# A change to a kernel

A Trainium2 kernel in raw Bass for eight cores. Each change is traced through the code before it is run; then its result is given, and at the end why.

## The inputs

From the reference program:

~~~python
kernel_name = 'mk_recurrent_d1_jaxref_2048_30f04d'
~~~

The reference program's inputs, by name, type and shape, before any split over the cores:

~~~text
L0_attn_x: float32 [8, 2048, 2048]
L0_attn_Wq: float32 [2048, 2048]
L0_attn_Wk: float32 [512, 2048]
L0_attn_Wv: float32 [512, 2048]
L0_attn_Wo: float32 [2048, 2048]
L0_attn_q_norm_w: float32 [128]
L0_attn_k_norm_w: float32 [128]
L0_attn_Wrq: float32 [384, 2048]
L0_attn_Wrk: float32 [384, 2048]
L0_attn_graph_scale: float32 [12]
L0_ffn_gate_w: float32 [5632, 2048]
L0_ffn_up_w: float32 [5632, 2048]
L0_ffn_down_w: float32 [2048, 5632]
L0_ffn_gate_s: float32 [5632]
L0_ffn_up_s: float32 [5632]
L0_ffn_down_s: float32 [2048]
~~~

## The kernel

This version passes the check below. Parts that the changes do not touch are left out, as marked.

~~~python
import numpy as np
import ml_dtypes
from contextlib import ExitStack
import concourse.bass as bass
import concourse.mybir as mybir
from concourse.bass_utils import run_bass_kernel_spmd
F32 = mybir.dt.float32
BF16 = mybir.dt.bfloat16
AF = mybir.ActivationFunctionType
ALU = mybir.AluOpType
AX = mybir.AxisListType
S = 2048
E = 2048
NH = 16
NKV = 4
NGH = 12
INTER = 5632
NIC = INTER // 128
NEC = E // 128
NTT = S // 128
NG = 4
EPS_LN = 1e-5
EPS_RMS = 1e-6
INV_SQRT_D = float(1.0 / np.sqrt(128.0))
BMARGIN2 = 0.012
KB = 1024
NSLOT = 6
PIECE = 2048
P_K, P_Q, P_R, P_F = 0, 4, 20, 26
P_O = P_F + 2 * 132
N_PIECE = P_O
NKU = 8
NCF = 1 + 1 + 3 + 12 + 2 * NIC
NQK = NKU + 32
NUNIT = NQK + 12
NPAIR = NQK // 2
NSTEP = NIC
NROW = NIC // 2
PRODUCTS = ("A11", "S1", "S2", "S5", "A22", "S7", "S6")
NGO = 8
NXW = 8
AHEAD = 5
NOS = 8
NVS = 8
VLAG = 3
NQUAD = 16 * (1 + 2 + 3 + 4)
VSUM_G = 2
def _ap(h, off, dims):
    return bass.AP(h, off, dims)
def group_of(p):
    return (1, 0, 2, 3)[p]
def quads_before(p, h):
    return 16 * sum(group_of(pp) + 1 for pp in range(p)) + h * (group_of(p) + 1)
def vector_summed(g, i):
    return g >= VSUM_G and i < g
def vector_quads_before(p, h):
    return sum(16 * group_of(pp) for pp in range(p) if group_of(pp) >= VSUM_G) + (
        h * group_of(p) if group_of(p) >= VSUM_G else 0)
def vector_heads_before(p, h):
    return sum(16 for pp in range(p) if group_of(pp) >= VSUM_G) + (
        h if group_of(p) >= VSUM_G else 0)
def vector_read(k):
    for p in range(NG):
        n = 16 * (group_of(p) + 1)
        if k < n:
            h, i = divmod(k, group_of(p) + 1)
            return vector_quads_before(p, h) + i if vector_summed(group_of(p), i) else None
        k -= n
def fill_range(p, q):
    if p == 0:
        return 0, 0
    n = 16 * (group_of(p) + 1)
    return 64 * q // n, 64 * (q + 1) // n
def fill_tile(p, q):
    a, b = fill_range(p, q)
    return 16 * (p - 1) + b // 4 - 1 if b > a and b % 4 == 0 else None
def build_program():
    nc = bass.Bass("TRN2", target_bir_lowering=False)
    def dram(name, shape, dt, kind="ExternalInput"):
        return nc.dram_tensor(name, shape, dt, kind=kind)
# ... lines 81 to 107 left out
    with ExitStack() as L0:
        sbuf = lambda n, sh, dt: L0.enter_context(nc.sbuf_tensor(n, sh, dt))
        sem = lambda n: L0.enter_context(nc.semaphore(n))
# ... lines 111 to 181 left out
        with ExitStack() as PA:
            tp = PA.enter_context(nc.psum_tensor("tp", [128, 2 * E], BF16))
            vps = PA.enter_context(nc.psum_tensor("vps", [128, 2 * 512], F32))
        with ExitStack() as PB:
            ups = PB.enter_context(nc.psum_tensor("u_ps", [128, 2 * 1024], F32))
            sps = PB.enter_context(nc.psum_tensor("u_sum", [128, 1024], F32))
            rps = PB.enter_context(nc.psum_tensor("u_rot", [128, 1024], F32))
        with ExitStack() as PC:
            fps = PC.enter_context(nc.psum_tensor("f_ps", [128, 4096], F32))
        with ExitStack() as PD:
            dps = PD.enter_context(nc.psum_tensor("d_ps", [128, 4096], F32))
        with ExitStack() as PE_:
            sc = PE_.enter_context(nc.psum_tensor("sc", [128, 4 * 512], F32))
            ops = PE_.enter_context(nc.psum_tensor("o_ps", [128, 2 * 512], F32))
            sms = PE_.enter_context(nc.psum_tensor("sm_ps", [128, 512], F32))
            wps = PE_.enter_context(nc.psum_tensor("w_ps", [128, 512], F32))
        with ExitStack() as PF:
            fin = PF.enter_context(nc.psum_tensor("fin", [128, 4096], F32))
# ... lines 200 to 220 left out
        def ring_ap(i, a, n):
            o = (i % NSLOT) * PIECE + a
            return ring[:, o:o + n]
        def piece_loaded(eng, i):
            eng.wait_ge(ringL[i % NSLOT], 16 * (i // NSLOT + 1))
# ... lines 226 to 251 left out
        def o_slot(i):
            return (i % NOS) * PIECE
        def o_loaded(eng, i):
            eng.wait_ge(oL[i % NOS], 16 * (i // NOS + 1))
        def o_used(eng, i):
            ge, hq = i // 4, i % 4
            if ge >= 12 and ge < 15:
                eng.wait_ge((oT if hq == 3 else oW), (4 if hq == 3 else 12) * ge + 4 * (hq % 3) + 4)
            elif hq == 3:
                eng.wait_ge(oT, 4 * (ge + 1))
            else:
                eng.wait_ge(oW, 3 * (4 * ge + 3) + hq + 1)
        def unit(u):
            if u < NKU:
                return "k", u // 2, u % 2
            if u < NQK:
                return "q", (u - NKU) // 2, u % 2
            return "r", (u - NQK) // 2, u % 2
        def value_slot(t):
            o = t % 4 * 512
            return vst[t % NVS // 4][:, o:o + 512]
        def hidden(ic, a, n):
            if ic < 8:
                return xn[:, ic * S + 1024 + a:ic * S + 1024 + a + n]
            if ic < 24:
                return xn[:, 8 * S + (ic - 8) * 1024 + a:8 * S + (ic - 8) * 1024 + a + n]
            return hfm2[:, (ic - 24) * 1024 + a:(ic - 24) * 1024 + a + n]
        def step_pieces(n):
            half, m = n // NSTEP, n % NSTEP
            return P_F + 132 * half + 2 * m, P_F + 132 * half + 2 * m + 1
        def step_set(n):
            return (n + n // NSTEP) % 2
        def x_quadrant(t, e, stride=S):
            return [[NEC * S, 128], [stride, 8], [1, 512]], 8 * e * S + 512 * t
        def xsum(i):
            return (xs1, xs1, xs1, xs2, xs2)[i][:, (0, 1, 2, 0, 1)[i] * 4096:
                                                ((0, 1, 2, 0, 1)[i] + 1) * 4096]
        def product_weights(n, k, ec):
            pc0, pc1 = step_pieces(n)
            w = step_set(n)
            c = ec * 128
            return {"A11": lambda: ring_ap(pc0, c, 128),
                    "A22": lambda: ring_ap(pc1, 1024 + c, 128),
                    "S1": lambda: w1[w][:, c:c + 128],
                    "S5": lambda: w52[w][:, c:c + 128],
                    "S2": lambda: w52[w][:, 1024 + c:1024 + c + 128],
                    "S6": lambda: w67[w][:, c:c + 128],
                    "S7": lambda: w67[w][:, 1024 + c:1024 + c + 128]}[PRODUCTS[k]]()
        def product_tokens(k, ec):
            name = PRODUCTS[k]
            if name == "S2":
                return xn[:, ec * S:ec * S + 512]
            if name == "S5":
                return xn[:, ec * S + 512:ec * S + 1024]
            i = {"S1": 0, "A11": 1, "A22": 2, "S6": 3, "S7": 4}[name]
            return xsum(i)[:, ec * 512:(ec + 1) * 512]
        def kv_of(h):
            return h // 4
        def load_q(eng, p, half):
            eng.dma_start(
                out=qg[half][:, :],
                in_=_ap(spq_h, (group_of(p) * NH + 8 * half) * 128 * 512,
                        [[512, 128], [128 * 512, 8], [1, 512]]),
            ).then_inc(qL[half], 16)
# ... lines 316 to 331 left out
        with nc.Block("main") as block:
            @block.gpsimd
            def _(gpsimd):
                def load_wv(i):
                    gpsimd.dma_start(
                        out=wvs[:, i * PIECE:(i + 1) * PIECE],
                        in_=_ap(wv_h, i * 128 * PIECE, [[PIECE, 128], [1, PIECE]]),
                    ).then_inc(wvL[i], 16)
                def load_piece(i):
                    src, j = piece_source(i)
                    gpsimd.dma_start(
                        out=ring_ap(i, 0, PIECE),
                        in_=_ap(src, j * 128 * PIECE, [[PIECE, 128], [1, PIECE]]),
                    ).then_inc(ringL[i % NSLOT], 16)
# ... lines 346 to 351 left out
                for i in range(NSLOT, N_PIECE):
                    piece_used(gpsimd, i - NSLOT)
                    load_piece(i)
                    if P_F <= i < P_F + 80 and i % 5 == P_F % 5:
                        o = (i - P_F) // 5 * 128 * PIECE
                        gpsimd.dma_start(
# ... lines 358 to 370 left out
            def _(sync):
                def store_v(t):
                    sync.wait_ge(vE, t + 1)
                    sync.dma_start(
                        out=_ap(spv_h, t * 512, [[NTT * 512, 128], [1, 512]]),
                        in_=value_slot(t),
                    ).then_inc(vS[t % NVS], 16)
                def load_x(t):
                    sync.dma_start(
                        out=xt[:, (t % 4) * E:(t % 4 + 1) * E],
                        in_=_ap(x_h, t * 128 * E, [[E, 128], [1, E]]),
                    ).then_inc(xL[t % 4], 16)
# ... lines 383 to 444 left out
                def store_g(n):
                    hh, e, t = n // 32, n // 8 % 4, n % 8
                    sync.wait_ge(gE, n + 1)
                    sync.dma_start(
                        out=_ap(spg_h, (hh * 8 + t) * 128 * E + e * 512, [[E, 128], [1, 512]]),
                        in_=gout[:, (n % NGO) * 512:(n % NGO + 1) * 512],
                    ).then_inc(gS[n % NGO], 16)
                def load_downs(half):
                    sync.wait_ge(fH, NIC * (half + 1))
                    sync.dma_start(out=downs_b[:, :], in_=_ap(downs_h, 0, [[0, 128], [1, E]])
                                   ).then_inc(iD, 16)
                def load_x_quadrant(out, t, e):
                    sync.dma_start(
                        out=out,
                        in_=_ap(xnh_h, 8 * e * 1024 + 512 * t,
                                [[NEC * 1024, 128], [1024, 8], [1, 512]]),
                    ).then_inc(xnL, 16)
# ... lines 462 to 488 left out
                def store_y(i):
                    e, t = i // 4 % 4, group_of(i // 16) * 4 + i % 4
                    s = i % NXW
                    sync.wait_ge(oY, i + 1)
                    sync.dma_start(
                        out=_ap(y_h, t * 128 * E + e * 512, [[E, 128], [1, 512]]),
                        in_=xw[:, s * 512:(s + 1) * 512],
                    ).then_inc(yS[s], 16)
                    if i + AHEAD < 64:
                        load_w(i + AHEAD)
# ... lines 499 to 502 left out
                for p in range(NG):
                    n = group_of(p) + 1
                    for q in range(16 * n):
                        if q == 0 and p >= 1:
                            sync.wait_ge(eQ, quads_before(p, 0))
                            load_q(sync, p, 1)
                            if p + 1 < NG:
                                load_rq(sync, p + 1)
                        if q == 8 * n and p + 1 < NG:
                            sync.wait_ge(eQ, quads_before(p, 8))
                            load_q(sync, p + 1, 0)
                        i = fill_tile(p, q)
                        if i is not None:
                            store_y(i)
                for i in range(48, 64):
# ... lines 518 to 521 left out
            def _(tensor):
                tensor.wait_ge(iI, 16)
                def transposes(t):
                    tensor.wait_ge(aX, t + 1)
                    if t >= 2:
                        tensor.wait_ge(aE, t - 1)
                    for j in range(NEC):
                        mm = tensor.transpose(
                            tp[:, (t % 2) * E + j * 128:(t % 2) * E + (j + 1) * 128],
                            xnt[:, (t % 2) * E + j * 128:(t % 2) * E + (j + 1) * 128],
                            ident)
                    mm.then_inc(aT, 1)
                def value(t):
# ... lines 535 to 537 left out
                    for ec in range(NEC):
                        if t == 0 and ec % 4 == 0:
                            tensor.wait_ge(wvL[ec // 4], 16)
                        mm = tensor.matmul(
# ... lines 542 to 552 left out
                def sums(v):
                    po = (v % 2) * 1024
                    tensor.wait_ge(uSq, v + 1)
                    if v >= 1:
                        tensor.wait_ge(uLn, v)
                    else:
                        tensor.wait_ge(vE, NTT)
                    for q in range(2):
                        mm = tensor.matmul(
                            sps[:, q * 512:(q + 1) * 512], onesm,
                            usq[:, po + q * 512:po + (q + 1) * 512], start=True, stop=True)
                    mm.then_inc(uSm, 1)
                def norm_pair(w):
                    tensor.wait_ge(uN, 2 * w + 2)
                    if w >= 1:
                        tensor.wait_ge(uX, w)
                    else:
                        tensor.wait_ge(vE, NTT)
                    for c in range(4):
                        mm = tensor.matmul(
                            rps[32 * c:32 * c + 32, 0:512], onesm[:, 0:32],
                            usq2[:, c * 512:(c + 1) * 512], start=True, stop=True)
                    mm.then_inc(uNS, 1)
                def norm_relation(v):
                    po = (v % 2) * 1024
                    tensor.wait_ge(uSq, v + 1)
                    tensor.wait_ge(uX, NPAIR + v - NQK)
                    for q in range(2):
                        mm = tensor.matmul(
                            rps[:, q * 512:(q + 1) * 512], blkm,
                            usq[:, po + q * 512:po + (q + 1) * 512], start=True, stop=True)
                    mm.then_inc(uNS, 1)
                for u in range(NUNIT):
# ... lines 586 to 592 left out
                    for ec in range(NEC):
# ... lines 594 to 600 left out
                        if ec == NEC - 1:
                            mm.then_inc(uM, 1)
                        if ec == 2 and u % 2 == 1 and 3 <= u < NQK + 2:
                            norm_pair((u - 3) // 2)
                        if ec == 2 and u >= NQK + 2:
                            norm_relation(u - 2)
                        if ec == 3 and 1 <= u <= NQK:
                            sums(u - 1)
                for half in range(2):
                    fb = P_F + 132 * half
                    for m in range(NSTEP):
                        n = NSTEP * half + m
                        row, up = n // 2, n % 2
                        for k in range(7):
                            if k == 0:
# ... lines 616 to 618 left out
                                if m >= 2:
                                    tensor.wait_ge((fSi, fH)[up], 2 * row)
                                elif half == 0 and m == 0:
                                    tensor.wait_ge(uH, NUNIT)
                                elif half == 0:
# ... lines 624 to 642 left out
                            for ec in range(8):
# ... lines 644 to 647 left out
                                if ec == 7:
                                    mm.then_inc(fP, 1)
                                if n == 0 and k < 2 and ec == 3:
                                    norm_relation(NUNIT - 2 + k)
                    for e in range(4):
# ... lines 653 to 717 left out
                def weighted_values(p, h, i, k):
# ... lines 719 to 722 left out
                    for c in range(4):
                        if i == 0 and c == 0:
                            if x < 2:
                                tensor.wait_ge(dV, 56 + 4 + x + 1)
# ... lines 727 to 741 left out
                    if vector_summed(g, i):
                        mm.then_inc(eQ, 1)
                        return
                    first = i == g if g >= VSUM_G else i == 0
                    if first:
                        if x == 0:
# ... lines 748 to 750 left out
                    for c in range(4):
                        n0 = 128 * c if i == g else 0
                        off = slot + ((0, 512, 1024, 1280)[c] if i == g else 512 * c)
                        mm = tensor.matmul(
                            sms[:, n0:512], onesm, pt[:, off:off + 512 - n0],
                            start=(first and c == 0),
                            stop=(i == g and c == 3 and g < VSUM_G))
                    mm.then_inc(eQ, 1)
                def vector_sums(p, h):
                    x = 16 * p + h
                    tensor.wait_ge(eHl, vector_heads_before(p, h) + 1)
                    for w in range(2):
                        mm = tensor.matmul(
                            sms[:, :], onesm,
                            hilo[:, (x % 2) * 1024 + w * 512:(x % 2) * 1024 + (w + 1) * 512],
                            start=False, stop=(w == 1))
                    mm.then_inc(eSm, 1)
                def project(p, e, t, hq, out):
                    i = 16 * p + e * 4 + hq
                    if t == 0:
                        o_loaded(tensor, i)
                    if e == 0 and t == 0:
                        tensor.wait_ge(eNo, 16 * p + 4 * hq + 4)
                    for hi in range(4):
# ... lines 775 to 781 left out
                tensor.wait_ge(kL, 16 * 50)
                pending = None
                unsummed = None
                k = 0
                for p in range(NG):
                    n_i = group_of(p) + 1
                    tensor.wait_ge(rL[p % 2], 16 * 12 * (p // 2 + 1))
                    for h in range(NH):
                        if h % 8 == 0:
                            tensor.wait_ge(qL[h // 8], 16 * (p + 1))
                        for i in range(n_i):
                            scores(p, h, i, k)
                            if unsummed is not None:
                                vector_sums(*unsummed)
                                unsummed = None
                            if pending is not None:
                                weighted_values(*pending)
                                if (pending[2] == group_of(pending[0])
                                        and group_of(pending[0]) >= VSUM_G):
                                    unsummed = pending[:2]
                            pending = (p, h, i, k)
                            k += 1
                            for w in range(*fill_range(p, h * n_i + i)):
                                n = 16 * (p - 1) + w // 4
                                if w % 4 == 0:
                                    if n == 0:
                                        tensor.wait_ge(dV, 64)
                                    else:
                                        tensor.wait_ge(oV, n)
                                project(p - 1, w // 16, w // 4 % 4, w % 4, wps[:, :])
                weighted_values(*pending)
                vector_sums(NG - 1, NH - 1)
                for e in range(4):
# ... lines 815 to 817 left out
                    for hq, t in order:
                        if hq == 0:
                            if e == 0 and t % 2 == 0:
                                tensor.wait_ge(eEx, 2 * (NQUAD - 1) + t // 2 + 1)
                            elif e == 1 and t < 2:
                                tensor.wait_ge(eNo, 63 + t)
                            elif e == 1:
# ... lines 825 to 830 left out
            def _(scalar):
                scalar.wait_ge(cst, 1)
                def evac_v(t):
                    scalar.wait_ge(vM, t + 1)
                    if t >= NVS:
                        scalar.wait_ge(vS[t % NVS], 16 * (t // NVS))
                    scalar.copy(value_slot(t), vps[:, (t % 2) * 512:(t % 2 + 1) * 512]).then_inc(vE, 1)
                def evac_t(t):
                    scalar.wait_ge(aT, t + 1)
                    scalar.copy(
                        _ap(xn, t * 128, [[NEC * S, 128], [S, NEC], [1, 128]]),
                        _ap(tp, (t % 2) * E, [[2 * E, 128], [128, NEC], [1, 128]]),
                    ).then_inc(aE, 1)
                def inverse_std(t):
                    o = (t % 4) * 32
                    scalar.wait_ge(aS, t + 1)
                    scalar.activation(lnst[:, o + 26:o + 27], lnst[:, o + 25:o + 26], AF.Ln,
                                      bias=EPS_LN)
                    scalar.drain()
                    scalar.activation(lnst[:, o + 27:o + 28], lnst[:, o + 26:o + 27], AF.Exp,
                                      scale=-0.5).then_inc(aR, 1)
# ... lines 852 to 862 left out
                for u in range(NUNIT):
# ... lines 864 to 876 left out
                    scalar.activation(uln[:, :], sps[:, :], AF.Ln, bias=EPS_RMS,
                                      scale=1.0 / 128.0).then_inc(uLn, 1)
                    scalar.drain()
                    if u >= 2:
                        scalar.wait_ge(uH, u - 1)
# ... lines 882 to 888 left out
                def bounds():
                    scalar.wait_ge(bD, 1)
                    scalar.activation(maxq2[:, :], maxq2[:, :], AF.Ln, bias=1e-30)
                    scalar.activation(kvm[:, :], kvm[:, :], AF.Ln, bias=1e-30)
                    scalar.wait_ge(bL, 32)
                    scalar.activation(rbc[:, :], rbc[:, :], AF.Ln, bias=1e-30).then_inc(bN, 1)
                    scalar.wait_ge(bP, 1)
                    scalar.activation(maxq2[:, :], maxq2[:, :], AF.Exp, scale=0.5, bias=BMARGIN2)
                    scalar.activation(rb12[:, :], rb12[:, :], AF.Exp, scale=0.5,
                                      bias=BMARGIN2).then_inc(bN, 1)
# ... lines 899 to 927 left out
                for half in range(2):
                    for m in range(NSTEP):
                        n = NSTEP * half + m
                        row, up = n // 2, n % 2
                        if half == 1 and m == 0:
                            scalar.wait_ge(dV, 32)
                        scalar.wait_ge(fP, 7 * n + 1)
# ... lines 935 to 969 left out
                def log_sum(x):
                    so = (x % 2) * 512
                    p, h = x // 16, x % 16
                    if group_of(p) >= VSUM_G:
                        scalar.wait_ge(eSm, vector_heads_before(p, h) + 1)
                    else:
                        scalar.wait_ge(eQ, quads_before(p, h + 1))
                    if x >= 2:
                        scalar.wait_ge(eNo, x - 1)
                    scalar.activation(rcp[:, so:so + 512], sms[:, :], AF.Ln).then_inc(eSc, 1)
                def inverse_sum(x):
                    so = (x % 2) * 512
                    scalar.drain()
                    scalar.activation(rcp[:, so:so + 512], rcp[:, so:so + 512], AF.Exp,
                                      scale=-1.0).then_inc(eRc, 1)
                scalar.wait_ge(bB, 1)
                k = 0
                last = None
                for p in range(NG):
                    g = group_of(p)
                    for h in range(NH):
                        col = 4 * h + g
                        for i in range(g + 1):
                            for a in range(2):
                                scalar.wait_ge(eC, 2 * k + a + 1)
                                if k >= 3:
                                    scalar.wait_ge(eQ, k - 2)
                                    n = vector_read(k - 3)
                                    if n is not None and a == 0:
                                        scalar.wait_ge(eAc, n + 1)
                                lo, n = 0, 1024
# ... lines 1001 to 1007 left out
                            k += 1
                            if last is not None and i == (1 if g >= VSUM_G else 0):
                                log_sum(last)
                            if last is not None and i == min(1, g):
                                inverse_sum(last)
                        last = 16 * p + h
                log_sum(last)
                inverse_sum(last)
            @block.vector
            def _(vector):
# ... lines 1018 to 1020 left out
                def constants():
                    vector.wait_ge(iL, 16)
                    vector.tensor_scalar(qnw_eff[:, :], qnw, INV_SQRT_D, None, ALU.mult)
                    vector.tensor_scalar(gs_half[:, :], gs_cols[:, 0:1], 0.5, None, ALU.mult)
                    vector.scalar_tensor_tensor(gsb[:, :], cf[:, 5:17], -1.0, cf[:, 5:17],
                                                ALU.mult, ALU.max)
                def stats(t):
                    o = (t % 4) * 32
                    vector.wait_ge(xL[t % 4], 16 * (t // 4 + 1))
                    for c in range(4):
                        vector.bn_stats(
                            lnst[:, o + 6 * c:o + 6 * c + 6],
                            xt[:, (t % 4) * E + c * 512:(t % 4) * E + (c + 1) * 512])
                    vector.drain()
                    vector.bn_aggr(lnst[:, o + 24:o + 26], lnst[:, o:o + 24]).then_inc(aS, 1)
                def layer_norm(t):
                    o = (t % 4) * 32
                    vector.wait_ge(aR, t + 1)
                    if t >= 2:
                        vector.wait_ge(aT, t - 1)
                    vector.drain()
                    vector.tensor_scalar(
                        xnt[:, (t % 2) * E:(t % 2 + 1) * E], xt[:, (t % 4) * E:(t % 4 + 1) * E],
                        lnst[:, o + 24:o + 25], lnst[:, o + 27:o + 28],
                        ALU.subtract, ALU.mult).then_inc(aX, 1)
# ... lines 1046 to 1053 left out
                def pair_max(w):
                    vector.wait_ge(uNS, w + 1)
                    col = 16 + w if w < NKV else w - NKV
                    vector.reduce_max(mst[:, col:col + 1], rps[:, 0:512], AX.X).then_inc(uX, 1)
                def relation_max(v):
                    r = v - NQK
                    vector.wait_ge(uNS, NPAIR + r + 1)
                    vector.reduce_max(rst[:, r:r + 1], rps[:, :], AX.X).then_inc(uX, 1)
                def x_part(t, e):
                    return _ap(xn, 8 * e * S + 512 * t, [[NEC * S, 128], [S, 8], [1, 512]])
                def x_sum_out(i):
                    t, o = (xs1, xs1, xs1, xs2, xs2)[i], (0, 1, 2, 0, 1)[i] * 4096
                    return _ap(t, o, [[t.shape[1], 128], [512, 8], [1, 512]])
                def first_x_sum(i):
# ... lines 1068 to 1071 left out
                    a, b, op = ((x_part(0, 0), x_part(1, 1), ALU.add),
                                (x_part(1, 0), x_part(1, 1), ALU.subtract),
                                (x_part(0, 1), x_part(0, 0), ALU.subtract),
                                (x_part(0, 0), x_part(1, 0), ALU.add),
                                None)[i] or (None, None, None)
                    if i < 4:
                        v = vector.tensor_tensor(x_sum_out(i), a, b, op)
                    else:
                        v = vector.scalar_tensor_tensor(x_sum_out(4), x_part(0, 1), -1.0,
                                                        x_part(1, 1), ALU.mult, ALU.subtract)
                        v.then_inc(fX, 1)
                def second_x_sums():
                    vector.wait_ge(xnL, 64)
                    vector.tensor_tensor(x_sum_out(0), x_part(0, 0), x_part(1, 0), ALU.add)
                    vector.tensor_tensor(x_sum_out(1), x_sum_out(3), x_part(1, 0), ALU.subtract)
                    vector.tensor_tensor(x_sum_out(2), x_sum_out(4), x_part(0, 0), ALU.subtract)
                    vector.drain()
                    vector.tensor_tensor(x_sum_out(3), x_part(0, 0), x_sum_out(3), ALU.add)
                    vector.scalar_tensor_tensor(x_sum_out(4), x_sum_out(4), -1.0,
                                                x_part(1, 0), ALU.mult,
                                                ALU.subtract).then_inc(fX, 1)
                def weight_sums(n):
                    pc0, pc1 = step_pieces(n)
                    w = step_set(n)
                    piece_loaded(vector, pc0)
                    piece_loaded(vector, pc1)
                    if n == 1:
                        for i in range(2):
                            vector.wait_ge(rS[i], 16 * 8)
                    if n in (NSTEP, NSTEP + 1):
                        vector.wait_ge(fP, 7 * NSTEP)
                    elif n >= 2:
                        vector.wait_ge(fP, 7 * (n - 1))
                    if n == NSTEP + 1:
                        for i in range(NGO):
                            vector.wait_ge(gS[i], 16 * (32 // NGO))
                    o0, o1 = (pc0 % NSLOT) * PIECE, (pc1 % NSLOT) * PIECE
                    vector.tensor_tensor(w1[w][:, :], ring[:, o0:o0 + 1024],
                                         ring[:, o1 + 1024:o1 + 2048], ALU.add).then_inc(fW, 1)
                    rows = [[NSLOT * PIECE, 128], [o1 - o0, 2], [1, 1024]]
                    vector.tensor_tensor(
                        _ap(w52[w], 0, [[2048, 128], [1024, 2], [1, 1024]]),
                        _ap(ring, o0, rows), _ap(ring, o0 + 1024, rows),
                        ALU.add).then_inc(fW, 1)
                    vector.tensor_tensor(w67[w][:, :], ring[:, o1:o1 + 2048],
                                         ring[:, o0:o0 + 2048], ALU.subtract).then_inc(fW, 1)
                def combine(n):
                    row, up = n // 2, n % 2
                    bank = lambda b: fps[:, 2048 * up + b * 512:2048 * up + (b + 1) * 512]
                    p1, q1 = snap[:, 0:512], snap[:, 512:1024]
                    if n == NSTEP:
                        for i in range(NGO):
                            vector.wait_ge(gS[i], 16 * (32 // NGO))
                    def hidden_rows(a):
                        ic = row % NROW + NROW * a
                        vector.wait_ge(fSi, 2 * row + a + 1)
                        vector.drain()
                        vector.scalar_tensor_tensor(
                            hidden(ic, 0, 1024), fps[:, 2048 + 1024 * a:3072 + 1024 * a],
                            ups_c[:, ic:ic + 1], sg[:, a * 1024:(a + 1) * 1024],
                            ALU.mult, ALU.mult).then_inc(fH, 1)
                    vector.wait_ge(fA, 3 * n + 2)
                    vector.tensor_tensor(snap2[:, :], snap1[:, :], p1, ALU.add)
                    vector.wait_ge(fA, 3 * n + 3)
                    vector.drain()
                    vector.tensor_tensor(snap2[:, :], snap2[:, :], q1, ALU.subtract)
                    vector.wait_ge(fP, 7 * n + 4)
                    vector.tensor_tensor(snap1[:, :], snap1[:, :], bank(1), ALU.subtract)
                    vector.wait_ge(fP, 7 * n + 5)
                    vector.drain()
                    vector.tensor_tensor(snap1[:, :], snap1[:, :], bank(2), ALU.add)
                    vector.drain()
                    vector.tensor_tensor(fps[:, 2048 * up + 512:2048 * up + 1536],
                                         fps[:, 2048 * up + 512:2048 * up + 1536],
                                         snap[:, :], ALU.add).then_inc(fC, 1)
                    vector.wait_ge(fP, 7 * n + 6)
                    vector.tensor_tensor(bank(0), bank(0), snap1[:, :], ALU.add).then_inc(fC, 1)
                    if up:
                        hidden_rows(0)
                    vector.wait_ge(fP, 7 * n + 7)
                    vector.tensor_tensor(bank(3), bank(3), snap2[:, :], ALU.add).then_inc(fC, 1)
                    if up:
                        hidden_rows(1)
                vector.wait_ge(csL, 32)
                for u in range(NUNIT):
                    kind, oc, hh = unit(u)
                    po = (u % 2) * 1024
                    if u % 2 == 0 and 2 <= u <= NQK:
                        pair_max(u // 2 - 1)
                    if NQK + 1 <= u < NUNIT - 1:
                        relation_max(u - 1)
                    pv = ups[:, po:po + 1024]
                    if kind == "r":
                        r = u - NQK
                        ro = (r % 2) * 2048
                        vector.wait_ge(uSq, u + 1)
                        if r >= 2:
                            vector.wait_ge(rS[r % 2], 16 * r_stores(r - 2))
                        if oc % 3 == 0:
                            if oc < 3:
                                vector.tensor_copy(rout[:, ro + 1024:ro + 2048], pv)
                            else:
                                vector.tensor_scalar(rout[:, ro + 1024:ro + 2048], pv,
                                                     gs_half[:, 0:1], None, ALU.mult)
                        if oc < 3:
                            gc = gs_half[:, 0:1] if oc == 0 else gs_cols[:, oc:oc + 1]
                            vector.tensor_scalar(rout[:, ro:ro + 1024], pv, gc, None,
                                                 ALU.mult).then_inc(uH, 1)
                        else:
                            vector.tensor_copy(rout[:, ro:ro + 1024], pv).then_inc(uH, 1)
                        if r < 5:
                            first_x_sum(r)
                        continue
                    vector.wait_ge(uRs, u + 1)
                    if u >= 2:
                        vector.wait_ge(uN, u - 1)
                    w = qnw_eff[:, 0:1] if kind == "q" else knw
                    vector.scalar_tensor_tensor(
                        uhat[:, po:po + 1024], pv, w, urs[:, po:po + 1024],
                        ALU.mult, ALU.mult).then_inc(uH, 1)
                    vector.drain()
                    vector.tensor_tensor(ut2[:, :], uhat[:, po:po + 1024],
                                         cosf[:, hh * 1024:(hh + 1) * 1024], ALU.mult)
                    vector.tensor_tensor(ut1[0:64, :], uhat[64:128, po:po + 1024],
                                         sinf[64:128, hh * 1024:(hh + 1) * 1024], ALU.mult)
                    vector.tensor_tensor(ut1[64:128, :], uhat[0:64, po:po + 1024],
                                         sinf[0:64, hh * 1024:(hh + 1) * 1024], ALU.mult)
                    if u >= 4:
                        vector.wait_ge(uS[u % 4], 16 * (u // 4))
                    if u < 2:
                        for t in range(NTT - NVS + 4 + 2 * u, NTT - NVS + 6 + 2 * u):
                            vector.wait_ge(vS[t % NVS], 16 * (NTT // NVS))
                    vector.drain()
                    vector.tensor_tensor(uout[:, (u % 4) * 1024:(u % 4 + 1) * 1024],
                                         ut1[:, :], ut2[:, :], ALU.add).then_inc(uO, 1)
                for i in range(4):
                    vector.wait_ge(uS[i], 16 * 10)
                    vector.wait_ge(vS[i], 16 * (NTT // NVS))
                weight_sums(0)
                vector.wait_ge(uM, 2 * (P_F - 1) + 1)
                vector.tensor_copy(x_part(1, 0), x_part(1, 1)).then_inc(fX, 1)
                relation_max(NUNIT - 2)
                relation_max(NUNIT - 1)
                vector.wait_ge(xnS, 16)
                def bounds():
                    vector.drain()
                    vector.tensor_tensor(
                        rm[:, :], _ap(rst, 0, [[12, 128], [2, 6]]), _ap(rst, 1, [[12, 128], [2, 6]]),
                        ALU.max).then_inc(bA, 1)
                    vector.wait_ge(bL, 32)
                    vector.tensor_tensor(
                        _ap(kv2, 0, [[8, 128], [4, 2], [1, 4]]),
                        _ap(mrb, 16, [[80, 128], [40, 2], [1, 4]]),
                        _ap(mrb, 36, [[80, 128], [40, 2], [1, 4]]), ALU.max)
                    vector.tensor_copy(_ap(maxq2, 0, [[64, 128], [4, 16], [1, 4]]),
                                       _ap(mrb, 0, [[80, 128], [1, 16], [20, 4]]))
                    vector.drain()
                    vector.tensor_tensor(kvm[:, :], kv2[:, 0:4], kv2[:, 4:8],
                                         ALU.max).then_inc(bD, 1)
                    vector.wait_ge(bN, 1)
                    vector.tensor_tensor(
                        _ap(maxq2, 0, [[64, 128], [16, 4], [1, 16]]),
                        _ap(maxq2, 0, [[64, 128], [16, 4], [1, 16]]),
                        _ap(kvm, 0, [[4, 128], [1, 4], [0, 16]]), ALU.add)
                    vector.tensor_tensor(
                        _ap(rb12, 0, [[12, 128], [1, 4], [4, 3]]),
                        _ap(rbc, 0, [[24, 128], [6, 4], [1, 3]]),
                        _ap(rbc, 3, [[24, 128], [6, 4], [1, 3]]), ALU.add).then_inc(bP, 1)
                    vector.wait_ge(bN, 2)
                    vector.tensor_tensor(rb12[:, :], rb12[:, :], gsb[:, :], ALU.mult)
                    vector.tensor_scalar(bneg[:, 48:64], maxq2[:, 48:64], -1.0, None, ALU.mult)
                    vector.drain()
                    vector.scalar_tensor_tensor(
                        _ap(bneg, 0, [[64, 128], [4, 12], [1, 4]]),
                        _ap(maxq2, 0, [[64, 128], [4, 12], [1, 4]]), -1.0,
                        _ap(rb12, 0, [[12, 128], [1, 12], [0, 4]]),
                        ALU.mult, ALU.subtract).then_inc(bB, 1)
                for half in range(2):
                    for m in range(NSTEP):
                        if m + 1 < NSTEP:
                            weight_sums(NSTEP * half + m + 1)
                        combine(NSTEP * half + m)
                    if half == 0:
                        bounds()
                    vector.wait_ge(iD, 16 * (half + 1))
                    for n in range(32 * half, 32 * half + 32):
                        e, t = n // 8 % 4, n % 8
                        if n == 16:
                            second_x_sums()
                        if n == 24:
                            weight_sums(NSTEP)
                        vector.wait_ge(dT, n + 1)
                        if n >= 2:
                            vector.wait_ge(gE, n - 1)
                        vector.tensor_tensor(
                            dtmp[:, (n % 2) * 512:(n % 2 + 1) * 512],
                            dps[:, t * 512:(t + 1) * 512],
                            downs_b[:, e * 512:(e + 1) * 512], ALU.mult).then_inc(dV, 1)
                def add_quad(k, i):
                    po = (k % 3) * 2048
                    if i == 0:
                        vector.wait_ge(eEx, 2 * k + 2)
                        vector.tensor_tensor(acc[:, :], pt[:, po:po + 1024],
                                             pt[:, po + 1024:po + 2048],
                                             ALU.add).then_inc(eAc, 1)
                        return
                    for a in range(2):
                        vector.wait_ge(eEx, 2 * k + a + 1)
                        vector.drain()
                        v = vector.tensor_tensor(
                            acc[:, :], acc[:, :],
                            pt[:, po + a * 1024:po + (a + 1) * 1024], ALU.add)
                    v.then_inc(eAc, 1)
                def split_sum(p, h):
                    x = 16 * p + h
                    n = vector_heads_before(p, h)
                    ho = (x % 2) * 1024
                    vector.drain()
                    vector.tensor_tensor(acc[:, 0:512], acc[:, 0:512], acc[:, 512:1024], ALU.add)
                    if n >= 2:
                        vector.wait_ge(eSm, n - 1)
                    vector.drain()
                    vector.tensor_copy(hilo[:, ho:ho + 512], acc[:, 0:512])
                    vector.drain()
                    vector.tensor_tensor(hilo[:, ho + 512:ho + 1024], acc[:, 0:512],
                                         hilo[:, ho:ho + 512], ALU.subtract).then_inc(eHl, 1)
                def normalise(x):
                    p, h = x // 16, x % 16
                    so = (x % 2) * 512
                    oo = (p % 2) * NH * 512 + h * 512
                    vector.wait_ge(eRc, x + 1)
                    if p >= 2 and h == 0:
                        vector.wait_ge(oT, 16 * (p - 1))
                    vector.tensor_tensor(ob[:, oo:oo + 512], ops[:, so:so + 512],
                                         rcp[:, so:so + 512], ALU.mult).then_inc(eNo, 1)
                def output(i, acc):
                    s = i % NXW
                    vector.wait_ge(oT, i + 1)
                    vector.wait_ge(wL[s], 32 * (i // NXW + 1))
                    vector.tensor_tensor(
                        wtmp[:, (i % 2) * 512:(i % 2 + 1) * 512], acc,
                        gw[:, s * 512:(s + 1) * 512], ALU.mult).then_inc(oV, 1)
                    vector.drain()
                    vector.tensor_tensor(
                        xw[:, s * 512:(s + 1) * 512],
                        wtmp[:, (i % 2) * 512:(i % 2 + 1) * 512],
                        xw[:, s * 512:(s + 1) * 512], ALU.add).then_inc(oY, 1)
                k = 0
                last = None
                for p in range(NG):
                    g = group_of(p)
                    for h in range(NH):
                        for i in range(g + 1):
                            if vector_summed(g, i):
                                add_quad(k, i)
                            if i == g:
                                po = (k % 3) * 2048
                                for a in range(2):
                                    vector.wait_ge(eEx, 2 * k + a + 1)
                                    blocks = _ap(pt, po + 1024 * a,
                                                 [[3 * 2048, 128], [(512, 256)[a], 2], [1, 128]])
                                    vector.tensor_tensor(
                                        blocks, blocks,
                                        _ap(cb, 3 * 128, [[4 * 128, 128], [0, 2], [1, 128]]),
                                        ALU.mult).then_inc(eTr, 1)
                            if i == g and g >= VSUM_G:
                                split_sum(p, h)
                            if last is not None and i == min(g, VSUM_G):
                                normalise(last)
                            n = fill_tile(p, h * (g + 1) + i)
                            if n is not None:
                                output(n, wps[:, :])
                            k += 1
                        last = 16 * p + h
                normalise(last)
                for n in range(48, 64):
                    bank = 4 * (n // 4 % 2) + n % 4
                    output(n, fin[:, bank * 512:(bank + 1) * 512])
    return nc
def r_stores(r):
    n = 0
    for q in range(r % 2, r + 1, 2):
        n += 2 if (q // 2) % 3 == 0 else 1
    return n
def _prep_host(inputs):
    f32 = np.float32
    arr = lambda n: np.asarray(inputs[n], f32)
    g = {}
    strips = lambda WT: np.ascontiguousarray(
        WT.reshape(16, 128, WT.shape[1] // 128, 128).transpose(2, 1, 0, 3)
    ).reshape(WT.shape[1] // 128, 128, PIECE)
    g["wv"] = np.ascontiguousarray(
        arr("L0_attn_Wv").T.reshape(4, 4, 128, 512).transpose(0, 2, 1, 3)).reshape(4, 128, PIECE)
    g["wk"] = strips(arr("L0_attn_Wk").T)
    g["wq"] = strips(arr("L0_attn_Wq").T)
    g["wr"] = np.concatenate([strips(arr("L0_attn_Wrq").T), strips(arr("L0_attn_Wrk").T)])
    g["wg"] = strips(arr("L0_ffn_gate_w").T)
    g["wu"] = strips(arr("L0_ffn_up_w").T)
    blocks = lambda WT: np.ascontiguousarray(
        WT.reshape(-1, 4, 128, 4, 512).transpose(3, 0, 2, 1, 4)).reshape(-1, 128, PIECE)
    g["wd"] = blocks(arr("L0_ffn_down_w").T)
    g["wo"] = blocks(arr("L0_attn_Wo").T)
    gs = arr("L0_attn_graph_scale")
    g["cf"] = np.ascontiguousarray(np.concatenate([
        arr("L0_attn_q_norm_w").reshape(128, 1), arr("L0_attn_k_norm_w").reshape(128, 1),
        np.repeat(gs, 32).reshape(3, 128).T, np.tile(gs.reshape(1, 12), (128, 1)),
        arr("L0_ffn_gate_s").reshape(NIC, 128).T, arr("L0_ffn_up_s").reshape(NIC, 128).T], axis=1))
    g["downs_r"] = np.ascontiguousarray(arr("L0_ffn_down_s").reshape(1, E))
    bf = ml_dtypes.bfloat16
    g["cb"] = np.concatenate([
        np.eye(128), np.ones((128, 128)), np.kron(np.eye(4), np.ones((32, 32))),
        np.triu(np.ones((128, 128)))], axis=1).astype(bf)
    t = np.arange(S, dtype=np.float64)
    invf = 1.0 / (10000.0 ** (np.arange(0, 128, 2, dtype=np.float64) / 128.0))
    fr = np.outer(t, invf)
    emb = np.concatenate([fr, fr], axis=-1)
    g["cosf"] = np.ascontiguousarray(np.cos(emb).T.astype(f32))
    g["sinf"] = np.ascontiguousarray((np.sin(emb) * np.repeat([1.0, -1.0], 64)).T.astype(f32))
    return g
def kernel(**inputs):
    shared = _prep_host(inputs)
    x = np.asarray(inputs["L0_attn_x"], np.float32)
    nc = build_program()
    in_maps = []
    for c in range(8):
        m = dict(shared)
        m["x"] = np.ascontiguousarray(x[c])
        in_maps.append(m)
    res = run_bass_kernel_spmd(nc, in_maps, core_ids=list(range(8)))
    return np.stack([res.results[c]["y"] for c in range(8)], axis=0)
~~~

## The check

Each version is built for the chip and then run in the instruction-level simulator with its race detector on. The run must end, and the outputs must be finite and agree with the reference within bounds. A version can fail by a data race, a semaphore race, a deadlock, NaN or inf, wrong values, a read of memory that it has not written, or a refusal by the build. The simulator fills memory that was never written with NaN and refuses most reads of bytes that still belong to an earlier tile.

## Change 1, to the kernel above

~~~diff
--- before.py
+++ after.py
@@ -1334,13 +1334,15 @@
                                         blocks, blocks,
                                         _ap(cb, 3 * 128, [[4 * 128, 128], [0, 2], [1, 128]]),
                                         ALU.mult).then_inc(eTr, 1)
+                            n = fill_tile(p, h * (g + 1) + i)
+                            if n is not None and i == g:
+                                output(n, wps[:, :])
+                            if last is not None and i == min(g, VSUM_G):
+                                normalise(last)
+                            if n is not None and i < g:
+                                output(n, wps[:, :])
                             if i == g and g >= VSUM_G:
                                 split_sum(p, h)
-                            if last is not None and i == min(g, VSUM_G):
-                                normalise(last)
-                            n = fill_tile(p, h * (g + 1) + i)
-                            if n is not None:
-                                output(n, wps[:, :])
                             k += 1
                         last = 16 * p + h
                 normalise(last)
~~~

### Trace

1. The diff has one hunk, in the Vector attention loop over `p`, `h`, `i`.
 - `n = fill_tile(...)` is computed right after the mask multiply; it is pure Python and touches no memory.
 - `output(n, wps[:, :])` runs before `normalise(last)` when `i == g`. It touches `wps`, `gw`, `wtmp`, `xw`, waits on `oT` and `wL`, and increments `oV` and `oY`.
 - `normalise(last)` stays at `i == min(g, VSUM_G)`. It touches `ops`, `rcp`, `ob`, waits on `eRc` and `oT`, and increments `eNo`.
 - `output` for `i < g` still follows `normalise`.
 - `split_sum(p, h)` moves to the end of the body. It touches `acc`, `hilo`, waits on `eSm`, and increments `eHl`.

2. The `fill_tile` hoist: `k` is not an argument, and `h * (g + 1) + i` is unchanged. The set of tiles is the same and each is output once, because `i == g` and `i < g` cover every trip. Closed.

3. The `split_sum` move: can Tensor need `eHl` before Vector reaches it? `vector_sums(p, h)` is issued after the weighted values of the quad `(p, h, g)`, which become pending for the next trip. `unsummed` is therefore consumed one trip later, after the scores of `(p, h+1, 1)`. An `output` in quad `(p, h, g)` needs projections that Tensor issues in that same quad, ahead of `vector_sums(p, h)`. By `unsummed = pending[:2]`, this move alone makes no cycle in the steady trips. `acc` is rewritten only by the next head's `add_quad(k, 0)`, still later on Vector.

4. `output` before `normalise`: which trips change order? Both must fall on `i == g`, so `min(g, 2) == g`, meaning g = 0, 1 or 2. With `group_of(p)` = (1, 0, 2, 3), p = 0 has no fills because `fill_range` returns `0, 0`. That leaves p = 1 (g = 0) and p = 2 (g = 2). For p = 3, `normalise` runs at i = 2 and the outputs of i = 3 still follow it.

5. First fill trip: p = 1, h = 0, i = 0, q = 0. Here n = 16 * (0 + 1) = 16, so `fill_range(1, 0)` = (0, 4). `fill_tile(1, 0)` has b = 4, `b % 4 == 0`, and gives 16*0 + 1 - 1 = 0. Tile 0 is thus due on the very first quad of p = 1, where `last` = 15 and k = 32.

6. Vector on that trip: the mask waits for `eEx` to reach 65 and 66, fed by the scores of k = 32, which Tensor issues before its projections. Next comes `output(0, wps)`, whose first line is `vector.wait_ge(oT, i + 1)`, so `oT >= 1`. Only after it stands `normalise(15)`.

7. Question: can `oT` reach 1 without `normalise(15)`? Tensor in the same quad runs `project(p - 1, w // 16, w // 4 % 4, w % 4, ...)` for w = 0..3, that is `project(0, 0, 0, hq)` with hq = 0..3. Each has e = 0 and t = 0, so `tensor.wait_ge(eNo, 16 * p + 4 * hq + 4)` asks for 4, 8, 12 and finally 16.

8. The `eNo` count: only `normalise` increments it in the printed lines, once per head. Heads 0..14 of p = 0 are normalised within p = 0, since `last` lags by one head, giving 15. The sixteenth increment is `normalise(15)`, placed behind `output(0)` on Vector. Tensor stops at `eNo >= 16` with 15.

9. Does some earlier instruction raise `oT`? The increment sits in the left-out tail of `project`. `o_used` pairs `oT` with `hq == 3` and `oW` with the other three, and the helper's use in `output` is one count per finished tile. No `project` call precedes these four, and hq = 3 is the one blocked before its matmuls. Its wait is printed ahead of `for hi in range(4)`.

10. The cycle: Vector waits for `oT >= 1`, owed by Tensor after `eNo >= 16`; Tensor waits for `eNo >= 16`, owed by Vector after `output(0)`. The Trainium skill's overview page says that each engine has its own instruction stream and synchronizes through semaphores, and its PSUM page calls the Vector queue strict FIFO, so `normalise(15)` cannot overtake. Scalar's `inverse_sum(15)` may complete, but it does not raise `eNo`.

11. Remaining place, p = 2: n = 48, and `fill_range(2, 0)` to `(2, 2)` end at 1, 2 and 4, so tile 16 falls on i = 2 = g, again ahead of `normalise(31)`, while `project(1, 0, 0, 3)` asks for `eNo >= 32`. The same cycle would recur there.

12. Weighing: the `split_sum` move alone showed no fault. The swap of `output` and `normalise` closes a two-engine wait cycle at the first quad of p = 1, on every schedule and before any output tile of the last stage is stored. The forecast is a hang.

Verdict before the run: it deadlocks (chance of passing: 2 in 100).

### Result

The version deadlocked.

~~~text
DeadlockException: Deadlock detected!
simulate(): machine quiescent with 5 timeline(s) still parked — deadlock:
  Core 0: PE waits for DVE, DVE waits for PE.
  Core 0: PE is stuck at I-13566 (EventSemaphore, just before kernel.py:777): eNo (Sem189) is 15 and must be >= 16. DVE I-23437 (TensorTensor, kernel.py:1305) would add 1, but comes 6 instructions after I-23431, where DVE is stuck; 48 more instructions would add to it.
  Core 0: DVE is stuck at I-23431 (EventSemaphore, just before kernel.py:1311): oT (Sem203) is 0 and must be >= 1. PE I-13570 (Matmult, kernel.py:777) would add 1, but comes 4 instructions after I-13566, where PE is stuck; 63 more instructions would add to it.
  Core 0: ACT is stuck at I-19119 (EventSemaphore, just before kernel.py:1003): eC (Sem183) is 66 and must be >= 67. PE I-13578 (Matmult, kernel.py:711) would add 1, but comes 12 instructions after I-13566, where PE is stuck; 253 more instructions would add to it.
  Core 0: PL is stuck at I-712 (EventSemaphore, just before kernel.py:366): oW (Sem202) is 3 and must be >= 10. PE I-13597 (Matmult, kernel.py:777) would add 1, but comes 31 instructions after I-13566, where PE is stuck; 188 more instructions would add to it.
  Core 0: SP is stuck at I-1198 (EventSemaphore, just before kernel.py:493): oY (Sem205) is 0 and must be >= 1. DVE I-23435 (TensorTensor, kernel.py:1315) would add 1, but comes 4 instructions after I-23431, where DVE is stuck; 63 more instructions would add to it.
~~~

## Trying a fix

Step 10 found it: PE's eNo is 15 against 16 in `project`; DVE's oT is 0 against 1 in `output(0)`, before `normalise(15)`. Step 11 adds tile 16. Only heads h = 0 need the old order; the added line `if n is not None and i == g:` lacks that exception.

~~~diff
--- before.py
+++ after.py
@@ -1336,9 +1336,9 @@
                                         ALU.mult).then_inc(eTr, 1)
                             n = fill_tile(p, h * (g + 1) + i)
-                            if n is not None and i == g:
+                            if n is not None and i == g and h > 0:
                                 output(n, wps[:, :])
                             if last is not None and i == min(g, VSUM_G):
                                 normalise(last)
-                            if n is not None and i < g:
+                            if n is not None and (i < g or h == 0):
                                 output(n, wps[:, :])
                             if i == g and g >= VSUM_G:
~~~

The `eNo` wait of `project` exists only for e = 0 and t = 0, thus, of the tiles output in the loop over `p`, for tiles 0, 16 and 32, all due at h = 0. Later heads find 16 * p heads normalised and keep the swap. Each tile is still output once. The remaining risk is the moved `split_sum`, which now directly precedes the next write of `acc` without a drain, and hidden waits in `weighted_values`; both look harmless in queue order. Chance of passing: 88 in 100.

The patched version failed with a data race.

~~~text
RaceCondition: Single-core race (core 0)
WRITE(acc_90) without proper synchronization with prior op READ(acc_90) which is DVE instruction #1541, but this WRITE is only synchronized with DVE instructions through #1540.
Prior Instruction I-23627 : DVE TensorTensor out=[dt.bfloat16@hilo_91_set+512:[[2048, 128], [1, 512]]] in=[dt.float32@acc_90_set:[[1024, 128], [1, 512]], dt.bfloat16@hilo_91_set:[[2048, 128], [1, 512]]] op=AluOpType.subtract  update:S[eHl]++1
[cut]
~~~

### A second try, on top of the first

The deadlock is gone; a second fault that it hid now shows. DVE #1541, which reads `acc_90` and increments eHl, is the last subtract of `split_sum`; the later write is ordered only through #1540. That write is likely the first sum of `add_quad(k, 0)` for the next head: it waits only for `eEx`. Before the change, `output` followed `split_sum` in the trip i == g of every head with g = 2 or 3, and its `vector.drain()` finished that read. Moving `split_sum(p, h)` to the end of the body removed this cover. The repair has to supply a drain or a wait that covers the read, between the read and the write. A drain placed in the i == 0 branch of `add_quad`, beside the overwriting instruction, covers p = 2 and p = 3 and keeps the order of the change.

~~~diff
--- before.py
+++ after.py
@@ -1272,4 +1272,5 @@
                     if i == 0:
                         vector.wait_ge(eEx, 2 * k + 2)
+                        vector.drain()
                         vector.tensor_tensor(acc[:, :], pt[:, po:po + 1024],
                                              pt[:, po + 1024:po + 2048],
~~~

The drain completes the subtract's read of `acc` before the next head overwrites it. It waits only for earlier Vector instructions, changes no count and adds no cycle. The other buffers keep cover: `hilo` is written after the drains in `split_sum`, `wtmp` is reused two outputs later with a drain of `output` between. A hidden fault would have to lie in the cut message or in a later reordered trip. Chance of passing: 93 in 100.

The patched version passed the check.

The run confirms that the two conditions and the drain together close the cycle and the reported race; neither the drain alone nor the guard at p = 2 was tested apart, and nothing ran on a chip. The printed part of the race message does not name the overwriting instruction; that it is the first sum of `add_quad(k, 0)` comes from the printed Vector code, and the pass with the drain placed just before that sum bears it out. The patch cures both faults and keeps `split_sum` last. It gives up the swap at h = 0 of p = 1 and p = 2. The first forecast's "both look harmless in queue order" was false for `split_sum`: its run reported the race.

## Why change 1 failed

The rule for the deadlock comes from the code and the message: a producer must not stand, on its own in-order queue, behind a wait that needs its result. Before the change, `normalise(last)` came ahead of `output` in each trip that had both. The Trainium skill's PSUM page gives Vector's queue as strict FIFO, and its hang page lists unsatisfiable semaphore waits as a cause, so a chip would hang too (not run).

The rule for the second fault comes from the detector's message: queue order on Vector does not count as synchronization between a read of `acc` and its overwrite, although both are Vector instructions. A drain or a wait that covers the read must stand between them. The `eEx` wait in `add_quad` does not cover it, because in the printed lines Scalar's exponentials of the next quad do not depend on `eHl`; the lines of `scores` are left out, but the message shows that the last subtract was not covered.

The trace in hindsight. The forecast was right, by the true cause of the first stop. Steps 5 to 10 decided it.

Step 3 is false in "`acc` is rewritten only by the next head's `add_quad(k, 0)`": `split_sum` itself writes `acc[:, 0:512]`, and `add_quad` with i > 0 writes all of `acc`. It also took "still later on Vector" as enough for the overwrite. It checked the `split_sum` move for a wait cycle, rightly, but not for the drain that the move took from between the read and that overwrite. Step 12's "the `split_sum` move alone showed no fault" rests on this, and the race reported once the deadlock was gone contradicts it.

Step 9 leaned on the left-out tail of `project` for the `oT` increment; the deadlock message places it there. Step 11's second cycle at p = 2 recounts correctly, but no run reached it unpatched; the patched version keeps `normalise` ahead of `output` there at h = 0.

To carry over. When a call that waits on another engine moves ahead of a call that increments a semaphore on the same queue, take each trip where both run and check whether the awaited engine first needs that increment. When calls on one queue change order, check also which drain or wait used to stand between the last read of a buffer and its next overwrite.
